# A change to a kernel

A Trainium2 kernel in raw Bass. Each change is traced through the code before it is run; then its result is given, and at the end why.

## The inputs

The reference program's inputs, by name, type and shape:

~~~text
L0_attn_x: float32 [4, 512, 512]
L0_attn_Wq: float32 [512, 2048]
L0_attn_Wk: float32 [512, 2048]
L0_attn_Wv: float32 [512, 2048]
L0_attn_Wproj: float32 [2048, 512]
L0_attn_q_rms_w: float32 [128]
L0_attn_k_rms_w: float32 [128]
L0_attn_subln_w: float32 [128]
L0_ffn_w_router: float32 [512, 8]
L0_ffn_w_fc: float32 [8, 512, 512]
L0_ffn_w_proj: float32 [8, 512, 512]
~~~

## The kernel

This version passes the check below. Parts that the changes do not touch are left out, as marked.

~~~python
from contextlib import ExitStack
import numpy as np
import concourse.bass as bass
from concourse import mybir
dt = mybir.dt
F32, F32R = dt.float32, dt.float32r
ALU = mybir.AluOpType
ACT = mybir.ActivationFunctionType
AX = mybir.AxisListType
P = 128
QB = 4
QP = P // QB
B, T, C = 4, 512, 512
H, D = 16, 128
EPS = 1e-5
NT = B * T // P
TB = T // P
CT = C // P
HG = 4
NHG = H // HG
GW = HG * D
MASKED = 1e30
GROUP_SLOPE = 2.0 ** (-HG / 2)
E = 8
F = 512
FT = F // P
SLOT_TILES = 2 * NT + E - 1
REGION_TILES = NT + 1
SPARE_TILE = E * REGION_TILES
X_CLEARED = 2
# ... lines 31 to 36 left out
WB = 24
RAW = 8
# ... lines 39 to 44 left out
def piece(n):
    return (n + NT - 1) % NT * (QB * (NHG + 1)) + (n + NT - 1) // NT
def block_columns(ap):
# ... lines 48 to 58 stand in the diff
def rows_of(ap):
    return ap.rearrange("o p c -> (o p) c")
# ... lines 61 to 67 stand in the diff
    with ctx:
        def sb(name, shape, dtype=F32):
            return ctx.enter_context(nc.sbuf_tensor(name, shape, dtype))
        slopes = sb("slopes", [P, HG])
        qkw = sb("qkw", [P, 2])
        q_scale = sb("q_scale", [P, 1])
        half = sb("half", [P, HG])
# ... lines 75 to 77 left out
        kt_lo = sb("kt_lo", [P, 2, HG, T], F32R)
        vs = sb("vs", [P, 2, TB, GW])
# ... lines 80 to 87 stand in the diff
        prob_t = sb("prob_t", [P, T])
        dist = prob_t
        small = sb("small", [P, 64])
        k_ms, q_ms, y_ms = small[:, 0:4], small[:, 4:8], small[:, 8:12]
        k_r, q_r, y_r = small[:, 24:28], small[:, 28:32], small[:, 32:36]
        least = small[:, 36:40]
        row_sum = small[:, 40:48]
        def ps(name):
            return ctx.enter_context(nc.psum_tensor(name, [P, GW], F32))
        k_ps, q_ps, v_ps = ps("k_ps"), ps("q_ps"), ps("v_ps")
        kt_ps, qt_ps = ps("kt_ps"), out_first
        score_ps, prob_ps, y_ps = ps("score_ps"), ps("prob_ps"), ps("y_ps")
# ... lines 100 to 103 left out
        w_rounded, w_ready = sem("w_rounded"), sem("w_ready")
        x_rounded, x_ready = sem("x_rounded"), sem("x_ready")
        k_projected, q_projected, v_projected = sem("k_projected"), sem("q_projected"), sem("v_projected")
        k_squared, q_squared, y_squared = sem("k_squared"), sem("q_squared"), sem("y_squared")
        k_summed, q_summed, y_summed = sem("k_summed"), sem("q_summed"), sem("y_summed")
        k_rstd, q_rstd, y_rstd = sem("k_rstd"), sem("q_rstd"), sem("y_rstd")
        k_normed, q_normed, y_normed = sem("k_normed"), sem("q_normed"), sem("y_normed")
        k_turned, q_turned = sem("k_turned"), sem("q_turned")
        k_rounded, q_rounded = sem("k_rounded"), sem("q_rounded")
        k_ready, q_ready, v_ready = sem("k_ready"), sem("q_ready"), sem("v_ready")
        scored, logits_ready, probs_ready = sem("scored"), sem("logits_ready"), sem("probs_ready")
        probs_turned, prob_t_ready = sem("probs_turned"), sem("prob_t_ready")
# ... lines 116 to 121 stand in the diff
        y_slots = slots_y.rearrange("(k p) c -> k p c", p=P)
        block = ctx.enter_context(nc.Block())
        its = NHG * B
        def w_block(group_parity, m, c):
            return group_parity * 3 * CT + m * CT + c
        def raw_block(it, m):
            return ((it + 1) % 2) * CT + m
        FIRST = ((1, 0), (0, CT), (2, 0))
        last_it = its - 1
# ... lines 131 to 137 stand in the diff
                sp.nop(nofuse=True).then_inc(y_stored[b], 16)
            first = w_all[0:CT, :, :].rearrange("c p (m j) -> m p c j", m=3)
            sp.dma_start(x_raw[:, 0, :], x_t[0]).then_inc(x_loaded[0], 16)
            for m, at in FIRST[0:2]:
                if m == 1:
                    for c in range(CT):
                        sp.dma_start(w_raw[:, at + c, :], first[m][:, c, :]).then_inc(k_first[c], 16)
                else:
                    sp.dma_start(w_raw[:, at:at + CT, :], first[m]).then_inc(w_first[m], 16)
# ... lines 147 to 149 left out
            sp.wait_ge(w_ready, CT)
            sp.dma_start(w_raw[:, 0:CT, :], first[2]).then_inc(w_first[2], 16)
            sp.dma_start(x_raw[:, 1, :], x_t[1]).then_inc(x_loaded[1], 16)
            sp.dma_start(dist[:, :], dist_d).then_inc(dist_loaded, 16)
            sp.dma_start(subln[:, :], subln_d).then_inc(early_loaded, 16)
# ... lines 155 to 160 stand in the diff
            def body(it, last):
                sp.wait_ge(w_ready, it * 3 + 3 * (CT - 1) + 1)
# ... lines 163 to 179 stand in the diff
                            .then_inc(x_loaded[i % 2], 16)
# ... lines 181 to 183 left out
                    tiles = slice(n * X_CLEARED, (n + 1) * X_CLEARED) if last else bass.ds(n * X_CLEARED, X_CLEARED)
                    sp.dma_start(x_slots[:, tiles, :], zeros_d.unsqueeze(1).to_broadcast([P, X_CLEARED, C]))\
# ... lines 186 to 191 stand in the diff
            sp.dma_start(x_slots[:, its * TB * X_CLEARED:, :], zeros_d.unsqueeze(1).to_broadcast([P, left, C]))\
                .then_inc(x_cleared, 16)
            body(last_it, True)
            sp.wait_ge(y_stored[0], 16 * (((NHG - 1) * NT + 2) // 2 + 2))
            sp.wait_ge(y_turned, NHG)
            load_blocks(sp, w_raw[:, CT:2 * CT, :], y_scratch, 1, y_loaded[1])
            sp.wait_ge(y_normed, its * TB + 1)
# ... lines 199 to 225 stand in the diff
                nc.scalar.activation(one(vs[:, bass.ds(parity, 1), i, :]), v_ps[:, :], ACT.Copy)\
                    .then_inc(v_ready, 1)
            def round_first(m, at, first=0, last=CT):
                for c in range(first, last):
# ... lines 230 to 233 left out
                    nc.scalar.activation(w_hi[:, w_block(0, m, c), :], w_raw[:, at + c, :], ACT.Copy)\
                        .then_inc(w_rounded, 1)
            def round_y(g):
                act.wait_ge(y_turned, g + 1)
                nc.scalar.activation(yt_hi[:, g, :], turned[g % 2], ACT.Copy, scale=subln[:, 0:1])\
                    .then_inc(yt_rounded, 1)
            def round_last(h):
# ... lines 241 to 270 stand in the diff
                                             bias=least[:, h:h + 1],
                                             accum_out=row_sum[:, (i % 2) * HG + h:(i % 2) * HG + h + 1])\
                            .then_inc(probs_ready, 1)
                    def keep_prob_t(h):
                        act.wait_ge(probs_turned, n * HG + h + 1)
# ... lines 276 to 305 stand in the diff
                    keep_prob_t(2)
# ... lines 307 to 327 stand in the diff
        @block.gpsimd
        def _(pool):
            def rstd(ms, r, summed, ready, count):
                pool.wait_ge(summed, count)
                nc.gpsimd.tensor_tensor(r, ms, half[:, :], ALU.pow).then_inc(ready, 1)
            def rstd_y(count):
                rstd(y_ms, y_r, y_summed, y_rstd, count)
            def rstd_kq(count):
                rstd(k_ms, k_r, k_summed, k_rstd, count)
                rstd(q_ms, q_r, q_summed, q_rstd, count)
# ... lines 338 to 348 stand in the diff
            rstd_y(its * TB + 1)
        @block.vector
# ... lines 351 to 363 stand in the diff
                                        y_r.unsqueeze(1).unsqueeze(3).to_broadcast([P, QB, HG, QP]), ALU.mult)\
                    .then_inc(y_normed, 1)
            def split_x(parity, count):
# ... lines 367 to 388 stand in the diff
            nc.vector.memset(row_sum, 1.0).then_inc(set_up, 1)
            def split_first(s, m, at, first=0, last=CT):
                for c in range(first, last):
                    dve.wait_ge(w_rounded, s * CT + c + 1)
                    blk = w_block(0, m, c)
                    nc.vector.tensor_tensor(w_lo[:, blk, :], w_raw[:, at + c, :], w_hi[:, blk, :],
# ... lines 395 to 419 stand in the diff
                    nc.vector.tensor_scalar(bias[:, h, :], dist[:, :], slopes[:, h:h + 1], None, ALU.mult)\
                        .then_inc(biases_set, 1)
                dve.wait_ge(biases_set, HG)
                dve.nop(nofuse=True)
            def next_biases(hg):
                dve.wait_ge(logits_ready, (hg + 1) * B * TB * HG)
# ... lines 426 to 428 left out
                dve.wait_ge(biases_set, hg * HG + 2 * HG)
                dve.nop(nofuse=True)
            def turn_y(g, tile=0):
                if tile * NHG + g >= 2:
                    dve.wait_ge(yt_ready, tile * NHG + g - 1)
                nc.vector.transpose(turned_columns(turned[g % 2]), w_raw[:, CT + g, :]).then_inc(y_turned, 1)
            def split_y(g):
                dve.wait_ge(yt_rounded, g + 1)
                nc.vector.scalar_tensor_tensor(yt_lo[:, g, :], turned[g % 2], subln[:, 0:1],
                                               yt_hi[:, g, :], ALU.mult, ALU.subtract).then_inc(yt_ready, 1)
            def split_last(h):
                dve.wait_ge(wp_rounded, h + 1)
                blk = proj_block((NHG - 1) * HG + h)
                nc.vector.tensor_tensor(w_lo[:, blk, :], w_raw[:, last_block[h], :], w_hi[:, blk, :],
                                        ALU.subtract).then_inc(wp_ready, 1)
            def body(hg, b, last):
                it = hg * B + b
                for i in range(TB):
                    n = it * TB + i
# ... lines 448 to 453 stand in the diff
                        nc.vector.tensor_tensor_reduce(
                            out=logit[:, 0:width], in0=score_ps[:, 0:width],
# ... lines 456 to 491 stand in the diff
                        dve.wait_ge(y_loaded[1], 16 * QB)
                        turn_y(0, 1)
# ... lines 494 to 507 stand in the diff
                with dve.Fori(0, B) as b:
                    body(hg, b, False)
                next_biases(hg)
# ... lines 511 to 517 stand in the diff
        def _(pe):
            def project(out, m, x_buf, parity, first=0, last=3 * CT):
                for s in range(first, last):
                    c, part = divmod(s, 3)
                    xs = (x_hi, x_hi, x_lo)[part][:, x_buf, c * P:(c + 1) * P]
                    ws = one((w_hi, w_lo, w_hi)[part][:, bass.ds(w_block(parity, m, c), 1), :])
                    mm = nc.tensor.matmul(out[:, :], xs, ws, start=(s == 0), stop=(s == 3 * CT - 1))
                return mm
            def turn(out, src, done):
                for h in range(HG):
                    mm = nc.tensor.transpose(out[:, h * P:(h + 1) * P], src[:, h * D:(h + 1) * D], ident[:, :])
                mm.then_inc(done, 1)
# ... lines 530 to 539 left out
            pe.wait_ge(set_up, 5)
            pe.wait_ge(x_ready, 1)
            project_first(0, k_ps, 0, 1)
            keep_busy(5)
            project_first(0, k_ps, 1, 4).then_inc(k_projected, 1)
            keep_busy(6)
            project_first(1, q_ps).then_inc(q_projected, 1)
            pe.wait_ge(const_loaded, 48)
            pe.wait_ge(k_normed, 1)
# ... lines 549 to 556 stand in the diff
                    pe.wait_ge(wp_ready, HG)
                for h in range(HG):
                    for part in range(3):
                        ys = (yt_hi, yt_hi, yt_lo)[part][:, g, h * P:(h + 1) * P]
                        ws = (w_hi, w_lo, w_hi)[part][:, proj_block(g * HG + h), :]
                        mm = nc.tensor.matmul(out_first[:, :], ys, ws, start=(g == h == part == 0),
                                              stop=(g == NHG - 1 and h == HG - 1 and part == 2))
                return mm
            def body(it, last):
# ... lines 566 to 575 stand in the diff
                                             start=True, stop=True).then_inc(scored, 1)
                            return
                        for part in range(3):
                            qs = (qt_hi, qt_hi, qt_lo)[part][:, h, :]
# ... lines 580 to 597 left out
                    if i == 0:
                        pe.wait_ge(k_first_kept, it + 1)
                    else:
# ... lines 601 to 642 stand in the diff
                        project_y(3).then_inc(projected, 1)
            with pe.Fori(0, last_it) as it:
                body(it, False)
            body(last_it, True)
    def wait_for_y(engine):
        engine.wait_ge(y_stored[0], 16 * (its * TB // 2 + 2))
        engine.wait_ge(y_stored[1], 16 * (its * TB // 2 + 1))
# ... lines 650 to 660 left out
def mixture_phase(nc, sem, y_scratch, subln, out_first, seam, wait_for_y, x_d, w_experts,
                   x1_now, slot_now, x_cleared, zeros, slots_x, slots_g, slots_y, y_cleared, out_d, tables, shared,
                  x_nat, turned, route_tables, const_loaded, x_loaded):
    ident, w_raw, w_hi, w_lo, x1, slot, we_split, raw_loaded, dispatched, gates_sent = shared
    end_i, n_tiles, bases, owner, from_tile, tables_known = tables
    y_turned, yt_rounded, yt_ready, projected, wp_loaded, wp_rounded, wp_ready, y_loaded = seam
    ctx = ExitStack()
    with ctx:
        def sb(name, shape, dtype=F32):
            return ctx.enter_context(nc.sbuf_tensor(name, shape, dtype))
        w_r, before, experts, run, floors, tiles, past = route_tables
# ... lines 672 to 679 left out
        half = sb("half2", [P, 1])
# ... lines 681 to 685 left out
        over = sb("over", [P, E, NT])
# ... lines 687 to 689 left out
        logits = sb("logits", [P, E])
# ... lines 691 to 726 left out
        set_up = sem("p_set_up")
        summed, stats_done = sem("res_summed"), sem("stats_done")
# ... lines 729 to 766 left out
            def round_y(g, count, s):
                act.wait_ge(y_turned, count)
                if s is not None and g == NHG - 1:
                    act.wait_ge(projected, s + 1)
                elif s is not None:
                    act.wait_ge(group_projected, (s - 1) * (NHG - 1) + g + 1)
                nc.scalar.activation(yt_hi[:, g, :], turned[g % 2], ACT.Copy, scale=subln[:, 0:1])\
                    .then_inc(yt_rounded, 1)
# ... lines 775 to 851 left out
            def turn_y(src, g, split):
                dve.wait_ge(yt_ready, split)
                nc.vector.transpose(turned_columns(turned[g % 2]), src[:, g, :]).then_inc(y_turned, 1)
            def split_y(g, count):
                dve.wait_ge(yt_rounded, count)
                nc.vector.scalar_tensor_tensor(yt_lo[:, g, :], turned[g % 2], subln[:, 0:1],
                                               yt_hi[:, g, :], ALU.mult, ALU.subtract).then_inc(yt_ready, 1)
# ... lines 859 to 1039 left out
            def project(b, g):
                for h in range(HG):
                    for part in range(3):
                        ys = (yt_hi, yt_hi, yt_lo)[part][:, g, h * P:(h + 1) * P]
                        ws = (w_hi, w_lo, w_hi)[part][:, proj_block(g * HG + h), :]
                        mm = nc.tensor.matmul(out_ps[b][:, :], ys, ws, start=(g == h == part == 0),
                                              stop=(g == NHG - 1 and h == HG - 1 and part == 2))
                return mm
# ... lines 1048 to 1083 left out
        WT = CT + FT
# ... lines 1085 to 1089 left out
        ahead = sb("ahead", [P, E])
# ... lines 1091 to 1128 left out
        def slot_steps(engine, slot_step, first=0):
# ... lines 1130 to 1259 left out
            def round_x(b, count):
                act.wait_ge(xs_turned, count)
                nc.scalar.activation(xt_hi[:, b, :], xt_ps[b][:, :], ACT.Copy).then_inc(xt_rounded, 1)
# ... lines 1263 to 1310 left out
            def split_x(b, count):
                dve.wait_ge(xt_rounded, count)
                nc.vector.tensor_tensor(xt_lo[:, b, :], xt_ps[b][:, :], xt_hi[:, b, :], ALU.subtract)\
                    .then_inc(xt_ready, 1)
            def square(b, count):
                dve.wait_ge(relu_done, count)
                nc.vector.tensor_tensor(hid[:, b, :], relu[:, :], relu[:, :], ALU.mult).then_inc(hid_ready, 1)
# ... lines 1318 to 1502 left out
        def _(pe):
# ... lines 1504 to 1509 stand in the diff
    ctx = ExitStack()
    with ctx:
        def sem(name):
            return ctx.enter_context(nc.semaphore(name))
        def sb(name, shape, dtype=F32):
            return ctx.enter_context(nc.sbuf_tensor(name, shape, dtype))
        w_raw = sb("w_raw", [P, RAW, GW])
        w_hi = sb("w_hi", [P, WB, GW], F32R)
        w_lo = sb("w_lo", [P, WB, GW], F32R)
        ident = sb("ident", [P, P])
# ... lines 1520 to 1536 stand in the diff
            for t in range(2):
                sp.dma_start(x_nat[t], a["x"].rearrange("(t p) c -> t p c", p=P)[t]).then_inc(x_loaded[t], 16)
        def load_route_consts(sp):
            sp.dma_start(w_r, a["w_router"].rearrange("(c p) e -> p c e", p=P)).then_inc(const_loaded, 16)
            for dst, name in zip((before, experts, run, floors, tiles), ("before", "experts", "bases", "floors", "tiles")):
                sp.dma_start(dst, a[name]).then_inc(const_loaded, 16)
        early_loaded = sem("early_loaded")
        x_cleared, y_cleared = sem("x_cleared"), sem("y_cleared")
        out_first = ctx.enter_context(nc.psum_tensor("out_first", [P, GW], F32))
        seam = (sem("y_turned"), sem("yt_rounded"), sem("yt_ready"), sem("projected"), sem("wp_loaded"),
                sem("wp_rounded"), sem("wp_ready"), [sem("y_loaded0"), sem("y_loaded1")])
# ... lines 1548 to 1554 stand in the diff
                  sb("n_tiles", [P, E]),
                  sb("bases", [P, E]),
                  sb("owner", [P, SLOT_TILES], dt.int32),
                  sb("from_tile", [P, SLOT_TILES], dt.int32),
# ... lines 1559 to 1564 left out
        mixture_phase(nc, sem, y_scratch, subln, out_first, seam, wait_for_y, a["x"], a["w_experts"],
# ... lines 1566 to 1568 left out
def layout(inputs):
# ... lines 1570 to 1574 left out
    def rows(v):
# ... lines 1576 to 1580 left out
    experts = np.concatenate([np.asarray(inputs["L0_ffn_w_fc"]).reshape(E, CT, P, F),
                              np.asarray(inputs["L0_ffn_w_proj"]).reshape(E, FT, P, C)], axis=1)
    bases = np.arange(E) * REGION_TILES * P
    floors = bases[:, None] + np.concatenate([[-1], P * np.arange(1, NT)])[None, :]
# ... lines 1585 to 1596 left out
        "tiles": rows(np.repeat(np.arange(SLOT_TILES), E)),
# ... lines 1598 to 1609 left out
~~~

## The check

Each version is built for the chip and then run in the instruction-level simulator with its race detector on. The run must end, and the outputs must be finite and agree with the reference within bounds. A version can fail by a data race, a semaphore race, a deadlock, NaN or inf, wrong values, a read of memory that it has not written, or a refusal by the build. The simulator fills memory that was never written with NaN and refuses most reads of bytes that still belong to an earlier tile.

## Change 1, to the kernel above

~~~diff
--- before.py
+++ after.py
@@ -48,11 +48,12 @@
     return ap.rearrange("p (b h i) -> p b h i", b=QB, h=HG)
 def turned_columns(ap):
     return ap.rearrange("p (h a j) -> p a h j", h=HG, a=QB)
-def load_blocks(sp, dst, y_scratch, tile, done):
+def load_blocks(sp, dst, y_scratch, tile, done, first=0, last=NHG):
     for b in range(QB):
-        at = tile * (QB * (NHG + 1)) + b * (NHG + 1) + 1
-        rows = y_scratch[at:at + NHG, :, :] if isinstance(tile, int) else y_scratch[bass.ds(at, NHG), :, :]
-        sp.dma_start(dst[b * QP:(b + 1) * QP, :, :].rearrange("p g (a c) -> p (g a) c", a=QB),
+        at = tile * (QB * (NHG + 1)) + b * (NHG + 1) + 1 + first
+        n = last - first
+        rows = y_scratch[at:at + n, :, :] if isinstance(tile, int) else y_scratch[bass.ds(at, n), :, :]
+        sp.dma_start(dst[b * QP:(b + 1) * QP, first:last, :].rearrange("p g (a c) -> p (g a) c", a=QB),
                      rows.rearrange("g (a j) c -> j (g a) c", a=QB)).then_inc(done, 16)
 def one(ap):
     return ap.rearrange("p o c -> p (o c)")
@@ -61,7 +62,7 @@
 def attention_phase(nc, sem, x_t, w_all, qk_w, consts, y_scratch, ident, w_raw, w_hi, w_lo, early_loaded, subln_d, subln, yn,
                     w_last, out_first, seam, zeros_d, slots_x, slots_y, x_cleared, y_cleared, kept, early):
     ident_d, dist_d, slopes_d = consts
-    x_raw, kn, q_store, ksq, qsq = kept
+    x_raw, kq, kq_in, kq_scratch = kept
     load_first_x, load_route_consts = early
     y_turned, yt_rounded, yt_ready, projected, wp_loaded, wp_rounded, wp_ready, y_loaded = seam
     ctx = ExitStack()
@@ -80,8 +81,8 @@
         qt_hi = sb("qt_hi", [P, HG, P], F32R)
         qt_lo = sb("qt_lo", [P, HG, P], F32R)
         kt_first = sb("kt_first", [P, HG, P])
-        ysq = sb("ysq", [P, HG, D + 1])
-        qn, qt_first = q_store[:, 0:GW], q_store[:, P:P + GW].rearrange("p (h t) -> p h t", h=HG)
+        sq = sb("sq", [P, HG, D + 2])
+        kq_sq, y_sq, squares = sq[:, :, 0:D + 1], sq[:, :, 1:D + 2], sq[:, :, 1:D + 1]
         bias = sb("bias", [P, HG, T])
         logit = sb("logit", [P, T])
         prob = sb("prob", [P, T])
@@ -116,6 +117,7 @@
         y_done = sem("y_done")
         k_first_kept = sem("k_first_kept")
         y_stored = [sem("y_stored0"), sem("y_stored1")]
+        kq_stored, kq_loaded = sem("kq_stored"), sem("kq_loaded")
         set_up, scale_set, biases_set = sem("set_up"), sem("scale_set"), sem("biases_set")
         fill_set, dist_loaded = sem("fill_set"), sem("dist_loaded")
         x_slots = slots_x.rearrange("(k p) c -> p k c", p=P)
@@ -131,7 +133,12 @@
         LAST_STEP = its * TB - 1
         turned = (x_raw[:, 0, :], x_raw[:, 1, :])
         yt_hi, yt_lo = kt_hi[:, 0, :, :], kt_lo[:, 0, :, :]
-        last_block = (CT - 1, 0, 1, 2)
+        last_block = (0, 1, 2, CT - 1)
+        kn, qn = kq_in[:, 0:GW], kq_in[:, GW:2 * GW]
+        kt, qt = w_raw[:, CT - 1, :], w_raw[:, 2 * CT - 1, :]
+        qt_first = qt.rearrange("p (h t) -> p h t", h=HG)
+        kq_parts = kq[:, :].rearrange("p (b m h i) -> p m h b i", b=QB, m=2, h=HG)
+        in_parts = kq_in[:, :].rearrange("p (a m h i) -> p m a h i", a=QB, m=2, h=HG)
         @block.sync
         def _(sp):
             for b in range(2):
@@ -155,6 +162,19 @@
             for n in (2, 3):
                 sp.wait_ge(x_ready, n - 1)
                 sp.dma_start(x_raw[:, n % 2, :], x_t[n]).then_inc(x_loaded[n % 2], 16)
+            def store_kq(t):
+                sp.wait_ge(k_normed, t + 1)
+                sp.wait_ge(q_normed, t + 1)
+                sp.dma_start(kq_scratch, kq[:, :]).then_inc(kq_stored, 16)
+            def load_kq(t):
+                sp.wait_ge(kq_stored, t * 16)
+                sp.wait_ge(k_turned, t)
+                sp.wait_ge(q_turned, t)
+                rows = kq_scratch.rearrange("(a j) (b c) -> b j a c", a=QB, b=QB)
+                for b in range(QB):
+                    sp.dma_start(kq_in[b * QP:(b + 1) * QP, :].rearrange("p (a c) -> p a c", a=QB), rows[b])\
+                        .then_inc(kq_loaded, 16)
+            store_kq(1)
             def store_y(n, b):
                 sp.dma_start(y_scratch[bass.ds(piece(n), QB, NHG + 1), :, :].rearrange("b t c -> t b c"),
                              yn[:, b, :].rearrange("p (b c) -> p b c", b=QB)).then_inc(y_stored[b], 16)
@@ -163,17 +183,23 @@
                 sp.dma_start(w_raw[:, bass.ds(raw_block(it, 0), 3), :].rearrange("p m j -> p (m j)"),
                              rows_of(w_all[bass.ds(it + CT, 1), :, :])).then_inc(w_loaded, 16)
                 for i in range(TB):
-                    if last:
+                    if last and i == TB - 1:
+                        sp.wait_ge(k_ready, its * TB)
+                        sp.wait_ge(q_ready, its * TB)
+                        load_blocks(sp, w_raw[:, CT:2 * CT, :], y_scratch, 0, early_loaded, NHG - 1, NHG)
+                        sp.dma_start(w_raw[:, last_block[i], :], w_last[:, i, :]).then_inc(wp_loaded, 16)
+                    else:
+                        load_kq(it * TB + i + 1)
+                    if last and i >= 1:
                         sp.wait_ge(w_ready, last_it * 3 + 3 * CT + i)
-                        sp.dma_start(w_raw[:, last_block[i], :], w_last[:, i, :]).then_inc(wp_loaded, 16)
+                        sp.dma_start(w_raw[:, last_block[i - 1], :], w_last[:, i - 1, :]).then_inc(wp_loaded, 16)
                     if last and i == TB - 1:
-                        sp.wait_ge(q_summed, its * TB)
-                        sp.wait_ge(q_turned, its * TB)
                         load_first_x(sp)
                         load_route_consts(sp)
-                    if last and i == 1:
+                    if last and i == 0:
                         sp.wait_ge(y_stored[1], 16 * (((NHG - 1) * NT + 1) // 2 + 2))
-                        load_blocks(sp, w_raw[:, CT:2 * CT, :], y_scratch, 0, early_loaded)
+                        sp.wait_ge(w_ready, last_it * 3 + 3 * CT)
+                        load_blocks(sp, w_raw[:, CT:2 * CT, :], y_scratch, 0, early_loaded, 0, NHG - 1)
                     if not last:
                         sp.wait_ge(x_ready, it * TB + i + 3)
                         sp.dma_start(x_raw[:, i % 2, :], rows_of(x_t[bass.ds((it * TB + i + 4) % NT, 1), :, :]))\
@@ -186,6 +212,8 @@
                         .then_inc(x_cleared, 16)
                     sp.dma_start(y_slots[n] if last else rows_of(y_slots[bass.ds(n, 1), :, :]), zeros_d)\
                         .then_inc(y_cleared, 16)
+                    if not (last and i >= TB - 2):
+                        store_kq(it * TB + i + 2)
             with sp.Fori(0, last_it) as it:
                 body(it, False)
             left = SPARE_TILE + 1 - its * TB * X_CLEARED
@@ -199,27 +227,30 @@
             store_y(its * TB, 0)
         @block.scalar
         def _(act):
-            def square(out, src, projected, count, done):
+            def square(src, projected, count, done, summed, last_sum):
                 act.wait_ge(projected, count)
-                nc.scalar.activation(out[:, :, 0:D], src[:, :].rearrange("p (h d) -> p h d", h=HG), ACT.Square,
+                if last_sum is not None:
+                    act.wait_ge(summed, last_sum)
+                nc.scalar.activation(squares, src[:, :].rearrange("p (h d) -> p h d", h=HG), ACT.Square,
                                      scale=float(D) ** -0.5).then_inc(done, 1)
-            def square_y(count):
+            def square_y(count, summed, last_sum):
                 if count is not None:
                     act.wait_ge(y_done, count)
-                nc.scalar.activation(ysq[:, :, 0:D].rearrange("p h (b i) -> p b h i", b=QB), block_columns(y_ps[:, :]),
+                act.wait_ge(summed, last_sum)
+                nc.scalar.activation(squares.rearrange("p h (b i) -> p b h i", b=QB), block_columns(y_ps[:, :]),
                                      ACT.Square, scale=float(D) ** -0.5).then_inc(y_squared, 1)
             def round_x(parity, loaded):
                 act.wait_ge(x_loaded[parity], loaded)
                 nc.scalar.activation(x_hi[:, parity, :], x_raw[:, parity, :], ACT.Copy).then_inc(x_rounded, 1)
-            def round_k(parity, i, count):
+            def round_k(parity, i, count, src):
                 act.wait_ge(k_turned, count)
                 nc.scalar.activation(
                     kt_hi[:, bass.ds(parity, 1), :, i * P:(i + 1) * P].rearrange("p a h t -> p (a h) t"),
-                    kt_ps[:, :].rearrange("p (h t) -> p h t", h=HG), ACT.Copy).then_inc(k_rounded, 1)
-            def round_q(i, count):
+                    src.rearrange("p (h t) -> p h t", h=HG), ACT.Copy).then_inc(k_rounded, 1)
+            def round_q(i, count, src):
                 act.wait_ge(q_turned, count)
                 out = qt_first if i == 0 else qt_hi[:, :, :]
-                nc.scalar.activation(out, qt_ps[:, :].rearrange("p (h t) -> p h t", h=HG),
+                nc.scalar.activation(out, src.rearrange("p (h t) -> p h t", h=HG),
                                      ACT.Copy, scale=q_scale[:, 0:1]).then_inc(q_rounded, 1)
             def keep_v(parity, i, count):
                 act.wait_ge(v_projected, count)
@@ -241,30 +272,35 @@
                 nc.scalar.activation(w_hi[:, proj_block((NHG - 1) * HG + h), :], w_raw[:, last_block[h], :], ACT.Copy)\
                     .then_inc(wp_rounded, 1)
             act.wait_ge(set_up, 1)
-            for sq in (ksq, qsq):
-                nc.scalar.activation(sq[:, :, D], half[:, :], ACT.Copy, scale=-2 * EPS).then_inc(set_up, 1)
+            nc.scalar.activation(sq[:, :, 0], half[:, :], ACT.Copy, scale=-2 * EPS).then_inc(set_up, 2)
             round_x(0, 16)
             round_first(*FIRST[0])
-            square(ksq, k_ps, k_projected, 1, k_squared)
+            square(k_ps, k_projected, 1, k_squared, None, None)
             round_first(*FIRST[1])
             round_first(*FIRST[2], 0, 1)
-            square(qsq, q_ps, q_projected, 1, q_squared)
+            square(q_ps, q_projected, 1, q_squared, k_summed, 1)
             round_first(*FIRST[2], 1, 3)
-            round_k(0, 0, 1)
+            round_k(0, 0, 1, kt_ps[:, :])
             round_first(*FIRST[2], 3, 4)
             round_x(1, 16)
             act.wait_ge(scale_set, 2)
-            round_q(0, 1)
+            round_q(0, 1, qt_ps[:, :])
+            square(k_ps, k_projected, 2, k_squared, q_summed, 1)
             keep_v(0, 0, 1)
+            round_x(0, 32)
+            square(q_ps, q_projected, 2, q_squared, k_summed, 2)
+            keep_v(0, 1, 2)
             act.wait_ge(set_up, 5)
-            nc.scalar.activation(ysq[:, :, D], row_sum[:, 4:8], ACT.Square, scale=EPS ** 0.5)
-            square_y(None)
+            nc.scalar.activation(sq[:, :, D + 1], row_sum[:, 4:8], ACT.Square, scale=EPS ** 0.5)
+            square_y(None, q_summed, 2)
             def body(it, last):
                 for i in range(TB):
                     n = it * TB + i
                     width = P * (i + 1)
                     nxt, nxt_i = (it % 2, i + 1) if i < TB - 1 else ((it + 1) % 2, 0)
+                    far, far_i = (it % 2, i + 2) if i < TB - 2 else ((it + 1) % 2, i + 2 - TB)
                     ahead = not (last and i == TB - 1)
+                    projects = not (last and i >= TB - 2)
                     def softmax(h):
                         act.wait_ge(logits_ready, n * HG + h + 1)
                         nc.scalar.activation(prob[:, 0:width], logit[:, 0:width], ACT.Exp, scale=-1.0,
@@ -276,30 +312,29 @@
                         nc.scalar.activation(prob_t[:, 0:width], prob_ps[:, 0:width], ACT.Copy)\
                             .then_inc(prob_t_ready, 1)
                     softmax(0)
-                    if ahead:
-                        square(ksq, k_ps, k_projected, n + 2, k_squared)
+                    if projects:
+                        square(k_ps, k_projected, n + 3, k_squared, y_summed, n + 1)
                     keep_prob_t(0)
-                    if not (last and i >= 2):
-                        round_x(i % 2, it * 32 + 16 * (i // 2 + 2))
+                    if not (last and i >= 1):
+                        round_x((i + 1) % 2, it * 32 + 16 * ((i + 3) // 2 + 1))
                     softmax(1)
-                    if ahead:
-                        square(qsq, q_ps, q_projected, n + 2, q_squared)
-                    else:
-                        act.wait_ge(early_loaded, 16 + 16 * QB)
-                        round_y(2)
+                    if projects:
+                        square(q_ps, q_projected, n + 3, q_squared, k_summed, n + 3)
                     keep_prob_t(1)
                     if not ahead:
                         round_y(3)
-                    if i < 3:
+                    for m in ((0, 1), (2,), (), ())[i]:
                         act.wait_ge(w_loaded, it * 16 + 16)
                         nc.scalar.activation(
-                            one(w_hi[:, bass.ds(w_block((it // CT + 1) % 2, i, it % CT), 1), :]),
-                            one(w_raw[:, bass.ds(raw_block(it, i), 1), :]), ACT.Copy).then_inc(w_rounded, 1)
+                            one(w_hi[:, bass.ds(w_block((it // CT + 1) % 2, m, it % CT), 1), :]),
+                            one(w_raw[:, bass.ds(raw_block(it, m), 1), :]), ACT.Copy).then_inc(w_rounded, 1)
                     softmax(2)
+                    if last and i == TB - 3:
+                        round_y(0)
                     if last and i == TB - 2:
-                        round_y(0)
+                        round_y(2)
                     if ahead:
-                        round_k(nxt, nxt_i, n + 2)
+                        round_k(nxt, nxt_i, n + 2, kt)
                     else:
                         act.wait_ge(wp_loaded, 16 * HG)
                         round_last(0)
@@ -307,21 +342,23 @@
                     if not ahead:
                         round_last(1)
                     softmax(3)
-                    if last and i == TB - 2:
+                    if last and i == TB - 3:
                         round_y(1)
-                    if ahead:
-                        round_q(nxt_i, n + 2)
+                    if i > 0 and ahead:
+                        round_q(nxt_i, n + 2, qt)
                     else:
                         round_last(2)
                     keep_prob_t(3)
-                    if ahead:
-                        keep_v(nxt, nxt_i, n + 2)
-                    else:
+                    if i == 0:
+                        round_q(nxt_i, n + 2, qt)
+                    if projects:
+                        keep_v(far, far_i, n + 3)
+                    if not ahead:
                         round_last(3)
                     now_half = slice((i % 2) * HG, (i % 2 + 1) * HG)
                     act.wait_ge(probs_ready, n * HG + HG)
-                    nc.scalar.activation(ysq[:, :, D], row_sum[:, now_half], ACT.Square, scale=EPS ** 0.5)
-                    square_y(n + 1)
+                    nc.scalar.activation(sq[:, :, D + 1], row_sum[:, now_half], ACT.Square, scale=EPS ** 0.5)
+                    square_y(n + 1, q_summed if projects else y_summed, n + 3 if projects else n + 1)
             with act.Fori(0, last_it) as it:
                 body(it, False)
             body(last_it, True)
@@ -338,11 +375,12 @@
             def body(it, last):
                 for i in range(TB):
                     rstd_y(it * TB + i + 1)
-                    if not (last and i == TB - 1):
-                        rstd_kq(it * TB + i + 2)
+                    if not (last and i >= TB - 2):
+                        rstd_kq(it * TB + i + 3)
             nc.gpsimd.memset(logit[:, 0:P], 0.0).then_inc(fill_set, 1)
             pool.wait_ge(set_up, 5)
             rstd_kq(1)
+            rstd_kq(2)
             with pool.Fori(0, last_it) as it:
                 body(it, False)
             body(last_it, True)
@@ -351,13 +389,23 @@
         def _(dve):
             def heads(ap):
                 return ap.rearrange("p (h d) -> p h d", h=HG)
-            def row_means(sq, ms, squared, count, done):
+            def row_means(terms, ms, squared, count, done):
                 dve.wait_ge(squared, count)
-                nc.vector.tensor_reduce(ms, sq[:, :, :], AX.X, ALU.add).then_inc(done, 1)
+                nc.vector.tensor_reduce(ms, terms, AX.X, ALU.add).then_inc(done, 1)
             def normalise(out, src, r, ready, count, done):
                 dve.wait_ge(ready, count)
                 nc.vector.tensor_tensor(heads(out), heads(src[:, :]),
                                         r.unsqueeze(2).to_broadcast([P, HG, D]), ALU.mult).then_inc(done, 1)
+            def normalise_part(m, src, r, ready, count, done):
+                dve.wait_ge(ready, count)
+                dve.wait_ge(kq_stored, (count - 2) * 16)
+                nc.vector.tensor_tensor(kq_parts[:, m], src[:, :].rearrange("p (h b i) -> p h b i", h=HG, b=QB),
+                                        r.unsqueeze(2).unsqueeze(3).to_broadcast([P, HG, QB, QP]), ALU.mult)\
+                    .then_inc(done, 1)
+            def turn_part(m, out, t, ready, done):
+                dve.wait_ge(kq_loaded, t * (16 * QB))
+                dve.wait_ge(ready, t)
+                nc.vector.transpose(turned_columns(out), in_parts[:, m]).then_inc(done, 1)
             def normalise_y(out, count):
                 dve.wait_ge(y_rstd, count)
                 nc.vector.tensor_tensor(block_columns(out), block_columns(y_ps[:, :]),
@@ -367,22 +415,22 @@
                 dve.wait_ge(x_rounded, count)
                 nc.vector.tensor_tensor(x_lo[:, parity, :], x_raw[:, parity, :], x_hi[:, parity, :],
                                         ALU.subtract).then_inc(x_ready, 1)
-            def split_q(i, count):
+            def split_q(i, count, src):
                 dve.wait_ge(q_rounded, count)
                 if i == 0:
                     dve.nop(nofuse=True).then_inc(q_ready, 1)
                     return
-                nc.vector.scalar_tensor_tensor(qt_lo[:, :, :].rearrange("p h t -> p (h t)"), qt_ps[:, :], q_scale[:, 0:1],
+                nc.vector.scalar_tensor_tensor(qt_lo[:, :, :].rearrange("p h t -> p (h t)"), src, q_scale[:, 0:1],
                                                qt_hi[:, :, :].rearrange("p h t -> p (h t)"), ALU.mult, ALU.subtract)\
                     .then_inc(q_ready, 1)
-            def keep_first_k(count):
+            def keep_first_k(count, src):
                 dve.wait_ge(k_rounded, count)
-                nc.vector.tensor_copy(kt_first[:, :, :].rearrange("p h t -> p (h t)"), kt_ps[:, :]).then_inc(k_first_kept, 1)
-            def split_k(parity, i, count):
+                nc.vector.tensor_copy(kt_first[:, :, :].rearrange("p h t -> p (h t)"), src).then_inc(k_first_kept, 1)
+            def split_k(parity, i, count, src):
                 dve.wait_ge(k_rounded, count)
                 hi, lo = (t[:, bass.ds(parity, 1), :, i * P:(i + 1) * P].rearrange("p a h t -> p (a h) t")
                           for t in (kt_hi, kt_lo))
-                nc.vector.tensor_tensor(lo, kt_ps[:, :].rearrange("p (h t) -> p h t", h=HG), hi, ALU.subtract)\
+                nc.vector.tensor_tensor(lo, src.rearrange("p (h t) -> p h t", h=HG), hi, ALU.subtract)\
                     .then_inc(k_ready, 1)
             nc.vector.memset(half[:, :], -0.5).then_inc(set_up, 1)
             nc.vector.memset(y_ps[:, :], 0.0).then_inc(set_up, 1)
@@ -395,25 +443,31 @@
                                             ALU.subtract).then_inc(w_ready, 1)
             split_x(0, 1)
             split_first(0, *FIRST[0])
-            row_means(ksq, k_ms, k_squared, 1, k_summed)
+            row_means(kq_sq, k_ms, k_squared, 1, k_summed)
             split_first(1, *FIRST[1])
-            normalise(kn[:, :], k_ps, k_r, k_rstd, 1, k_normed)
+            normalise(kn, k_ps, k_r, k_rstd, 1, k_normed)
             split_first(2, *FIRST[2], 0, 1)
-            row_means(qsq, q_ms, q_squared, 1, q_summed)
+            row_means(kq_sq, q_ms, q_squared, 1, q_summed)
             dve.wait_ge(const_loaded, 48)
             nc.vector.tensor_tensor(q_scale[:, :], qkw[:, 0:1], qkw[:, 1:2], ALU.mult).then_inc(scale_set, 1)
             dve.wait_ge(scale_set, 1)
             nc.vector.tensor_scalar(q_scale[:, :], q_scale[:, :], -float(D) ** -0.5, None, ALU.mult)\
                 .then_inc(scale_set, 1)
             split_first(2, *FIRST[2], 1, 2)
-            normalise(qn[:, :], q_ps, q_r, q_rstd, 1, q_normed)
+            normalise(qn, q_ps, q_r, q_rstd, 1, q_normed)
             split_first(2, *FIRST[2], 2, 3)
-            keep_first_k(1)
+            keep_first_k(1, kt_ps[:, :])
             split_first(2, *FIRST[2], 3, 4)
             split_x(1, 2)
-            split_k(0, 0, 1)
+            split_k(0, 0, 1, kt_ps[:, :])
             dve.wait_ge(scale_set, 2)
-            split_q(0, 1)
+            split_q(0, 1, qt_ps[:, :])
+            row_means(kq_sq, k_ms, k_squared, 2, k_summed)
+            split_x(0, 3)
+            normalise_part(1, k_ps, k_r, k_rstd, 2, k_normed)
+            row_means(kq_sq, q_ms, q_squared, 2, q_summed)
+            normalise_part(0, q_ps, q_r, q_rstd, 2, q_normed)
+            dve.wait_ge(w_ready, 3 * CT)
             dve.wait_ge(dist_loaded, 16)
             def set_biases():
                 for h in range(HG):
@@ -448,6 +502,7 @@
                     width = P * (i + 1)
                     nxt, nxt_i = (it % 2, i + 1) if i < TB - 1 else ((it + 1) % 2, 0)
                     ahead = not (last and i == TB - 1)
+                    projects = not (last and i >= TB - 2)
                     def logits(h):
                         dve.wait_ge(scored, n * HG + h + 1)
                         dve.nop(nofuse=True)
@@ -456,36 +511,45 @@
                             in1=bias[:, h, T - width:T], scale=1.0, scalar=3e38,
                             op0=ALU.add, op1=ALU.min, accum_out=least[:, h:h + 1]).then_inc(logits_ready, 1)
                     logits(0)
-                    row_means(ysq, y_ms, y_squared, n + 1, y_summed)
+                    row_means(y_sq, y_ms, y_squared, n + 1, y_summed)
                     dve.wait_ge(y_stored[i % 2], it * 32 + 16 * (i // 2 + 1))
                     normalise_y(yn[:, i % 2, :], n + 1)
-                    if ahead:
-                        row_means(ksq, k_ms, k_squared, n + 2, k_summed)
+                    if projects:
+                        row_means(kq_sq, k_ms, k_squared, n + 3, k_summed)
                     logits(1)
-                    if ahead:
-                        normalise(kn[:, :], k_ps, k_r, k_rstd, n + 2, k_normed)
-                    if last and i == TB - 2:
+                    if projects:
+                        normalise_part(1, k_ps, k_r, k_rstd, n + 3, k_normed)
+                    if not ahead:
+                        dve.wait_ge(early_loaded, 16 + 32 * QB)
+                        turn_y(3)
+                    if not (last and i >= 1):
+                        split_x((i + 1) % 2, n + 4)
+                    if projects:
+                        row_means(kq_sq, q_ms, q_squared, n + 3, q_summed)
+                    if last and i == TB - 3:
                         dve.wait_ge(early_loaded, 16 + 16 * QB)
                         turn_y(0)
+                    if last and i == TB - 2:
+                        turn_y(2)
+                    logits(2)
+                    if projects:
+                        normalise_part(0, q_ps, q_r, q_rstd, n + 3, q_normed)
                     if not ahead:
-                        turn_y(2)
-                        turn_y(3)
-                    if not (last and i >= 2):
-                        split_x(i % 2, n + 3)
+                        split_y(3)
+                    if last and i == TB - 3:
+                        turn_y(1)
                     if ahead:
-                        row_means(qsq, q_ms, q_squared, n + 2, q_summed)
-                    logits(2)
-                    if ahead:
-                        normalise(qn[:, :], q_ps, q_r, q_rstd, n + 2, q_normed)
-                    else:
-                        split_y(2)
-                        split_y(3)
-                    if last and i == TB - 2:
-                        turn_y(1)
+                        turn_part(1, kt, n + 1, k_ready, k_turned)
+                    if i > 0 and ahead:
+                        turn_part(0, qt, n + 1, q_ready, q_turned)
                     logits(3)
-                    if last and i == TB - 2:
+                    if i == 0:
+                        turn_part(0, qt, n + 1, q_ready, q_turned)
+                    if last and i == TB - 3:
                         split_y(0)
                         split_y(1)
+                    if last and i == TB - 2:
+                        split_y(2)
                     if not ahead:
                         for h in range(HG):
                             split_last(h)
@@ -494,14 +558,14 @@
                         turn_y(1, 1)
                     if ahead:
                         if nxt_i == 0:
-                            keep_first_k(n + 2)
-                        split_k(nxt, nxt_i, n + 2)
-                        split_q(nxt_i, n + 2)
-                    if i < 3:
-                        dve.wait_ge(w_rounded, it * 3 + 3 * CT + i + 1)
-                        blk = w_block((hg + 1) % 2, i, b)
+                            keep_first_k(n + 2, kt)
+                        split_k(nxt, nxt_i, n + 2, kt)
+                        split_q(nxt_i, n + 2, qt)
+                    for m in ((0, 1), (2,), (), ())[i]:
+                        dve.wait_ge(w_rounded, it * 3 + 3 * CT + m + 1)
+                        blk = w_block((hg + 1) % 2, m, b)
                         nc.vector.tensor_tensor(
-                            one(w_lo[:, bass.ds(blk, 1), :]), one(w_raw[:, bass.ds(raw_block(it, i), 1), :]),
+                            one(w_lo[:, bass.ds(blk, 1), :]), one(w_raw[:, bass.ds(raw_block(it, m), 1), :]),
                             one(w_hi[:, bass.ds(blk, 1), :]), ALU.subtract).then_inc(w_ready, 1)
             set_biases()
             with dve.Fori(0, NHG - 1) as hg:
@@ -511,7 +575,7 @@
             with dve.Fori(0, B - 1) as b:
                 body(NHG - 1, b, False)
             body(NHG - 1, B - 1, True)
-            row_means(ysq, y_ms, y_squared, its * TB + 1, y_summed)
+            row_means(y_sq, y_ms, y_squared, its * TB + 1, y_summed)
             dve.wait_ge(y_stored[0], 16 * (its * TB // 2 + 1))
             normalise_y(yn[:, 0, :], its * TB + 1)
         @block.tensor
@@ -549,8 +613,13 @@
             turn(kt_ps, kn, k_turned)
             project_first(2, v_ps, 0, 2)
             pe.wait_ge(q_normed, 1)
-            turn(qt_ps, qn[:, :], q_turned)
+            turn(qt_ps, qn, q_turned)
             project_first(2, v_ps, 2, 4).then_inc(v_projected, 1)
+            pe.wait_ge(x_ready, 2)
+            project(k_ps, 1, 1, 0).then_inc(k_projected, 1)
+            project(q_ps, 0, 1, 0).then_inc(q_projected, 1)
+            pe.wait_ge(v_ready, 1)
+            project(v_ps, 2, 1, 0).then_inc(v_projected, 1)
             def project_y(g):
                 pe.wait_ge(yt_ready, g + 1)
                 if g == NHG - 1:
@@ -566,10 +635,11 @@
                 for i in range(TB):
                     n = it * TB + i
                     now = it % 2
-                    xb = (i + 1) % 2
-                    wp = (it // B) % 2 if i < TB - 1 else ((it + 1) // B) % 2
+                    xb = i % 2
+                    wp = (it // B) % 2 if i < TB - 2 else ((it + 1) // B) % 2
                     width = P * (i + 1)
                     ahead = not (last and i == TB - 1)
+                    projects = not (last and i >= TB - 2)
                     def score(h):
                         if i == 0:
                             nc.tensor.matmul(score_ps[:, 0:width], qt_first[:, h, :], kt_first[:, h, :],
@@ -601,42 +671,38 @@
                         pe.wait_ge(k_ready, n + 1)
                     pe.wait_ge(q_ready, n + 1)
                     score(0)
-                    if ahead:
-                        pe.wait_ge(x_ready, n + 2)
-                        if i == TB - 1:
+                    if projects:
+                        pe.wait_ge(x_ready, n + 3)
+                        pe.wait_ge(k_normed, n + 2)
+                        if i == TB - 2:
                             pe.wait_ge(w_ready, it * 3 + (CT + 1) * 3)
                         project(k_ps, 1, xb, wp).then_inc(k_projected, 1)
+                    elif ahead:
+                        project_y(0)
                     else:
-                        project_y(0)
+                        project_y(2)
                     turn_probs(0)
                     score(1)
-                    if ahead:
+                    if projects:
+                        pe.wait_ge(q_normed, n + 2)
                         project(q_ps, 0, xb, wp).then_inc(q_projected, 1)
-                    else:
+                    elif ahead:
                         project_y(1)
-                    pe.wait_ge(v_ready, n + 1)
+                    pe.wait_ge(v_ready, n + 2 if ahead else n + 1)
                     pe.wait_ge(y_normed, n + 1)
                     attend(0)
                     turn_probs(1)
                     score(2)
-                    if ahead:
-                        pe.wait_ge(k_normed, n + 2)
-                        if i == 0:
-                            pe.wait_ge(k_ready, n + 1)
-                        turn(kt_ps, kn, k_turned)
+                    if projects:
                         project(v_ps, 2, xb, wp, 0, 4)
                     attend(1)
                     turn_probs(2)
                     score(3)
-                    if ahead:
+                    if projects:
                         project(v_ps, 2, xb, wp, 4, 8)
-                        pe.wait_ge(q_normed, n + 2)
-                        turn(qt_ps, qn[:, :], q_turned)
-                    else:
-                        project_y(2)
                     attend(2)
                     turn_probs(3)
-                    if ahead:
+                    if projects:
                         project(v_ps, 2, xb, wp, 8, 12).then_inc(v_projected, 1)
                     attend(3).then_inc(y_done, 1)
                     if not ahead:
@@ -1504,6 +1570,7 @@
             slots_tensor(pe, *route_tensor(pe))
 def build(nc, a, out_d):
     y_scratch = nc.dram_tensor("y_scratch", [NT * QB * (NHG + 1), P, P], F32).ap()
+    kq_scratch = nc.dram_tensor("kq_scratch", [P, 2 * GW], F32).ap()
     slots_x = nc.dram_tensor("slots_x", [(SPARE_TILE + 1) * P, C], F32).ap()
     slots_g = nc.dram_tensor("slots_g", [(SPARE_TILE + 1) * P, 1], F32).ap()
     slots_y = nc.dram_tensor("slots_y", [NHG * NT * P, C], F32).ap()
@@ -1520,17 +1587,14 @@
         subln = sb("subln", [P, 1])
         x1_now = sb("x1_now", [P, 2, C])
         x_raw = sb("x_raw", [P, 2, CT * P])
-        kn = sb("kn", [P, GW])
-        q_store = sb("q_store", [P, GW + P])
-        squares = sb("squares", [P, 2, HG * (D + 1)])
-        ksq, qsq = (squares[:, b, :].rearrange("p (h d) -> p h d", h=HG) for b in range(2))
-        x_nat = (kn[:, :], q_store[:, 0:C])
-        before, tiles = squares[:, 0, 0:P], squares[:, 0, P:P + SLOT_TILES * E]
-        at = P + SLOT_TILES * E
-        w_r = squares[:, 0, at:at + CT * E].rearrange("p (c e) -> p c e", c=CT)
-        experts, run = squares[:, 0, at + CT * E:at + CT * E + E], squares[:, 0, at + CT * E + E:at + CT * E + 2 * E]
-        floors = squares[:, 1, 0:E * NT]
-        past = squares[:, 1, E * NT:E * NT + SLOT_TILES * E].rearrange("p (k e) -> p k e", e=E)
+        kq = sb("kq", [P, 2 * GW])
+        kq_in = sb("kq_in", [P, 2 * GW])
+        x_nat = (kq[:, 0:C], kq[:, C:2 * C])
+        widths = (P, SLOT_TILES * E, CT * E, E, E, E * NT, SLOT_TILES * E)
+        starts = [sum(widths[:j]) for j in range(len(widths))]
+        before, tiles, w_r, experts, run, floors, past = (kq_in[:, s:s + w] for s, w in zip(starts, widths))
+        w_r = w_r.rearrange("p (c e) -> p c e", c=CT)
+        past = past.rearrange("p (k e) -> p k e", e=E)
         const_loaded = sem("p_const_loaded")
         x_loaded = [sem("xn_loaded0"), sem("xn_loaded1")]
         def load_first_x(sp):
@@ -1548,7 +1612,7 @@
         wait_for_y = attention_phase(nc, sem, a["x_t"], a["w_all"], a["qk_w"], (a["ident"], a["dist"], a["slopes"]),
                                      y_scratch, ident, w_raw, w_hi, w_lo, early_loaded, a["subln_w"], subln, x1_now,
                                      a["w_last"], out_first, seam, a["zeros"], slots_x, slots_y, x_cleared, y_cleared,
-                                     (x_raw, kn, q_store, ksq, qsq), (load_first_x, load_route_consts))
+                                     (x_raw, kq, kq_in, kq_scratch), (load_first_x, load_route_consts))
         slot_now = sb("slot_now", [P, 2, 2], dt.uint32)
         zeros = sb("zeros", [P, C])
         tables = (sb("end_i", [P, E], dt.int32),
~~~

### Trace

1. Hunks in order.
   - `load_blocks` gains `first`/`last`.
   - `kept` becomes `x_raw, kq, kq_in, kq_scratch`.
   - `ysq`, `ksq` and `qsq` merge into one `sq` of D+2 columns per head.
   - New semaphores are `kq_stored` and `kq_loaded`.
   - `last_block` becomes `(0, 1, 2, CT - 1)`. `kt`/`qt` are `w_raw` blocks 3 and 7, and `qt_first` lives in block 7.
   - SP gets `store_kq`/`load_kq` through DRAM, and the last-iteration loads move.
   - ACT: one shared `squares`, `round_k`/`round_q` with a `src`, projections two tiles ahead, and w rounding at i = 0 (m 0, 1) and i = 1 (m 2). `round_y` moves, and `round_q` is split by `i`.
   - Pool: counts go to n+3.
   - DVE: `normalise_part`, `turn_part` and new counts.
   - PE: the k/q turns leave the loop, `project` uses `xb = i % 2`, and a second tile is projected in the preamble.
   - `build`: route tables move into `kq_in`, and `x_nat` into `kq`.

2. Space and shapes. Per partition, kn 2048 + q_store 2560 + squares 4128 = 8736 bytes go, and kq + kq_in = 8192 come. `sq` is 4·130·4 = 2080 against 2064 for `ysq`. The route tables need 128+312+32+8+8+128+312 = 928 elements of the 1024 in `kq_in`. Operands of `normalise_part` have three free dims with one PSUM input, which is legal. Space closes.

3. `set_up`: half, y_ps and row_sum give 3 on DVE, and ACT adds 2 in one increment, so 5 is still reached. Column 0 of `sq` is the k/q epsilon and column D+1 the y epsilon; `kq_sq` and `y_sq` each include only their own.

4. Could one `squares` buffer be overwritten before it is reduced? Body n: square k waits `y_summed` n+1, square q waits `k_summed` n+3, and square_y waits `q_summed` n+3. DVE reduces in the order y, k, q. In the preamble the sums are k1, q1, k2, q2, each awaited by the next square. On the last two trips square_y waits `y_summed` n+1. Closed by `act.wait_ge(summed, last_sum)`.

5. x stream. Tile n+3 sits in slot (i+1)%2, and its loaded count is 16·((n+3)//2+1), equal to the coded value. Tile 3 is rounded in body 0 after `keep_v(0, 1, 2)`, so tile 1's reads of `x_hi` slot 1 are over. SP reloads a slot after `x_ready` n+3. The last body rounds only at i = 0, tile 63. Consistent.

6. `kt`/`qt` in `w_raw`. In the bodies the `w_all` loads use blocks 0-2 or 4-6, so they leave 3 and 7 clear. The preamble's `round_q` into block 7 follows `q_turned`, which follows `q_normed`, after DVE's `split_first(1, ...)`. `turn_part(0, qt, ...)` at i = 0 comes after `logits(3)`, hence after the last `score(3)` that reads `qt_first`. That ordering holds.

7. kq slots. `normalise_part` count c waits `kq_stored` (c-2)·16, which is the store of tile c-2, so `kq` may be rewritten. `load_kq(t)` waits for the store and for both turns of tile t-1, so `kq_in` is free. But who protects `kq_scratch`? SP body n issues `load_kq(n+1)` and later `store_kq(n+2)`, whose waits are `k_normed` and `q_normed` n+3. On DVE both come before `turn_part(1, kt, n + 1, ...)`, the first wait on `kq_loaded` (n+1)·64. So nothing printed makes the load finish reading before the store rewrites all of `kq_scratch`. Load and store map rows to DMA engines differently (partitions j of 32 against 128 rows), and the Trainium skill, in "DMA: Bandwidth & Descriptors", says nothing orders DMAs across the 16 engines. This is an open write-after-read in DRAM; only a detector that treats one queue as ordered would let it go.

8. ACT after `softmax(3)`. The code is `if i > 0 and ahead: round_q(nxt_i, n + 2, qt)` with `else: round_last(2)`, then `if i == 0: round_q(...)` after `keep_prob_t(3)`. At i = 0 `ahead` is True in every iteration, the last included, yet `i > 0` is False. So the `else` branch runs: `round_last(2)` is issued in all 16 iterations at i = 0, not only on the final tile.

9. What does that do? `round_last(2)` has no wait. It copies `w_raw[:, last_block[2], :]`, block 2, into `w_hi[:, proj_block(14), :]` and increments `wp_rounded`. `proj_block` is in left-out lines. All 24 blocks of `w_hi` serve attention weights through the first three groups, so this writes over a current hi weight or over the block of a coming one. If a later `w_rounded` write repairs it within that group, trips in later groups spoil it again. PE's v projection (steps 4 to 12) is not ordered against this ACT write where the block is a v block with c ≥ 1. For other blocks the write is ordered but the value is corrupt.

10. The counter. Before the final tile `wp_rounded` already stands at 16: it = 0 to 15 each add one at i = 0. DVE's `split_last(h)` waits for only `h + 1`, at most 4, so the wait is void. On the final tile ACT issues the real `round_last(2)` after `softmax(3)`, which waits for `logits(3)`. DVE goes from `logits(3)` straight to `split_last(0..3)`, reading `w_hi[proj_block(14)]` and `w_hi[proj_block(15)]`. Nothing orders those reads after ACT's writes.

11. Does another wait rescue step 10? `wp_loaded` is awaited only by ACT in the printed lines. Between `logits(3)` and `split_last` DVE waits for nothing from ACT that follows `softmax(3)`; `round_last(3)` is later still, after `keep_prob_t(3)`. The race holds whatever `proj_block` is.

12. Remaining places. The last loads: `w_ready` 57+i guards blocks 0, 1 and 2 at i = 1, 2, 3, and `k_ready`/`q_ready` 64 guard blocks 3 and 7. `turn_y`/`round_y`/`split_y` for 0, 1 fall at i = 1, for 2 at i = 2, for 3 at i = 3, in matching order. Waits go round without a cycle: PE's `k_normed` n+2 comes from DVE body n-1, and `load_kq(n+1)` needs turns from body n-1. No deadlock shows.

13. Weighing. A corrupted `w_hi` would end in wrong values, but the run is under the race detector. The unordered `kq_scratch` rewrite appears in body 0 if same-queue DMAs are not taken as ordered. The stray `round_last(2)` may race with the v projection, and it certainly leaves `split_last(2)` and `split_last(3)` unordered against ACT at the end. A data race is expected first, with wrong values the runner-up.

Verdict before the run: it fails with a data race (chance of passing: 3 in 100).

### Result

The version failed with a data race.

~~~text
RaceCondition: Single-core race (core 0)
WRITE(kq_scratch) without proper synchronization with prior op READ(kq_scratch) that updates kq_loaded to 16, but this WRITE only waited on kq_loaded >= 0. Both are SDMA packets (numbered per (queue, engine) ring, over the whole run, in the order their producers registered them): prior is packets on HWDGE queue of SP (qSPDynamicHW) engines 0,1,2,3,4,5,6,7,8,9,10,11,12,13,14,15 (#17 on engine 0); current is packets on HWDGE queue of SP (qSPDynamicHW) engines 0,1,2,3,4,5,6,7,8,9,10,11,12,13,14,15 (#25 on engine 0): the two DMAs spray these bytes over their engines differently (or the simulator d [cut]
Prior Instruction I-113 :  SP DMACopy wait:S[q_turned]>=R[SP_tmp_106] out=[dt.float32@kq_in_set:[[1024, 32], [256, 4], [1, 256]]] in=[dt.float32@kq_scratch_set:[[1024, 32], [32768, 4], [1, 256]]] queue=qSPDynamicHW mode=Copy oob_is_err=True cce_op=AluOpType.bypass single_packet=False ant_dge_precooked=True  update:S[kq_loaded]+=16
Current Instruction I-159 :  SP DMACopy wait:S[q_normed]>=R[SP_tmp_117] out=[dt.float32@kq_scratch_set:[[1024, 128], [1, 1024]]] in=[dt.float32@kq_set:[[1024, 128], [1, 1024]]] queue=qSPDynamicHW mode=Copy oob_is_err=True cce_op=AluOpType.bypass single_packet=False ant_dge_precooked=True  update:S[kq_stored]+=16
~~~

## Trying a fix

Step 7 found this: I-113 is a `load_kq` read of `kq_scratch`, I-159 the next `store_kq`, which waited on `kq_loaded >= 0`. `store_kq(t)` needs all four loads of t-1, 64 each time. Steps 8 to 11's stray `round_last(2)` needs `elif not ahead`.

~~~diff
--- before.py
+++ after.py
@@ -166,4 +166,5 @@
                 sp.wait_ge(k_normed, t + 1)
                 sp.wait_ge(q_normed, t + 1)
+                sp.wait_ge(kq_loaded, (t - 1) * (16 * QB))
                 sp.dma_start(kq_scratch, kq[:, :]).then_inc(kq_stored, 16)
             def load_kq(t):
@@ -347,5 +348,5 @@
                     if i > 0 and ahead:
                         round_q(nxt_i, n + 2, qt)
-                    else:
+                    elif not ahead:
                         round_last(2)
                     keep_prob_t(3)
~~~

`store_kq(n + 2)` now waits for (n+1)·64, which `load_kq(n + 1)` reaches earlier in the same SP body without needing that store, so no cycle arises; `store_kq(1)` waits for 0. `round_last` then runs four times in all, matching `wp_rounded` 1 to 4. The risk is a fault still hidden in the last iteration's moved loads or in left-out lines such as `proj_block`; the printed counts agree, so a pass is likelier. Chance of passing: 82 in 100.

The patched version passed the check.

The pass confirms that `kq_scratch` is no longer rewritten under a load; the patched version was not run on a chip. The wait is a cure: it asks for exactly the four loads of the previous tile, and it holds the store, with whatever SP issues after it, until those loads have landed. The same wait in `normalise_part`, with `(count - 2) * (16 * QB)`, would by the code also order the store after the loads, but holds DVE before each such normalisation; it was not run. The `elif` hunk was not run alone, so its effect is unproven.

## Why change 1 failed

Within one ring, a later packet's write comes after an earlier packet's read. Nothing orders packets on different engines, as the Trainium skill's page "DMA: Bandwidth & Descriptors" states, so where the split differs the shared queue does not order the store after the load, and a wait is needed, here on the full completion count of the loads.

A chip could be harmed too: another engine could overwrite bytes a load has yet to read, though no run shows how often. The kernel before the change had no `kq_scratch`.

The trace in hindsight. Step 7 decided it; the message reports the pair although both DMAs are on SP's queue, which settles its doubt about same-queue order. The message gives the differing engine split as one of two possible reasons and is cut off in the second. Steps 8 to 11 found a second fault, which the message does not show and the patched version removes with `elif not ahead:`. The damage described in step 9 rests partly on `proj_block`, whose lines are left out; the void wait in step 10 does not.

To carry over. When a change sends data through one reused DRAM scratch, check that each new store is ordered, by its own wait or through another engine's, after the full completion count of every load of the previous contents. Without that, one issuing queue is enough only where each byte is read and rewritten on the same ring. When an `if` gains a condition, recheck which trips now reach its `else`.
